# A change to a kernel

A Trainium2 kernel in Tile. Each change is traced through the code before it is run; then its result is given, and at the end why.

## The inputs

From the reference program:

~~~python
kernel_name = 'mk_cond_seq_d1_seqx_r2_a43de0'
~~~

The reference program's inputs, by name, type and shape:

~~~text
x: float32 [16, 512, 512]
cond_1024: float32 [16, 512]
mask_BxSxSx11_ik0: int32 [16, 512, 512, 11]
L0_cond_W_self: float32 [512, 1024]
L0_cond_b_self: float32 [512]
L0_cond_w_bias: float32 [11]
L0_cond_b_bias: float32 []
L0_cond_Wq: float32 [2, 512, 512]
L0_cond_bq: float32 [2, 512]
L0_cond_Wk: float32 [2, 512, 512]
L0_cond_bk: float32 [2, 512]
L0_cond_Wout: float32 [2, 16, 32, 512]
L0_cond_bout: float32 [2, 512]
~~~

## The kernel

This version passes the check below. Parts that the changes do not touch are left out, as marked.

~~~python
from contextlib import ExitStack
import concourse.bass as bass
import concourse.tile as tile
from concourse import mybir
from concourse._compat import with_exitstack
F32 = mybir.dt.float32
I32 = mybir.dt.int32
AF = mybir.ActivationFunctionType
ALU = mybir.AluOpType
AX = mybir.AxisListType
P = 128
NEG = -9000000000000000.0
@with_exitstack
def gat_kernel(
    ctx: ExitStack,
    tc: tile.TileContext,
    xT,
    xn,
    xkvT,
    qT,
    adj,
    wsT,
# ... lines 23 to 33 left out
):
    nc = tc.nc
    B, F, N = xT.shape
    NG, L = adj.shape[4], adj.shape[5]
    H, DH = 16, 32
    C = F // P
    HL = P // DH
    NT = N // P
    BM = B * NG
    S = 2 * NG
    W = H * S
    ND = NG - 1
    WD = H * 2 * ND
    R = P // HL
    ORDERED = [(2 * j + k, 2 * a + l) for j, l in ((0, 0), (1, 0), (1, 1), (0, 1)) for k in range(2) for a in range(2)]
    HA = 2
    RA = P // HA
    HH = H // HA
    UW = WD // C
    FW = W // C
    NH = N // 2
    NE = NG // 2
    HN = NH - NE
    HF = F // 2
    MW = 16
    RW = NG - MW
    SCALE = float(1.0 / DH**0.5)
    PSUM = bass.MemoryType.PSUM
    DRAM = bass.MemoryType.DRAM
    const = ctx.enter_context(tc.tile_pool(name="const", bufs=1))
    dram = ctx.enter_context(tc.tile_pool(name="dram", bufs=1, space=DRAM))
    load = ctx.enter_context(tc.tile_pool(name="load", bufs=2))
    sfp = ctx.enter_context(tc.tile_pool(name="sfp", bufs=3))
    msk = ctx.enter_context(tc.tile_pool(name="msk", bufs=2))
    acc = {}
    own = ctx.enter_context(tc.tile_pool(name="ps_own", bufs=1, space=PSUM))
    ps_v, ps_u = (own.tile([P, 512], F32, name=f"ps_{n}") for n in "vu")
    def bank(name, at=0):
        if at % C > 1:
            return (ps_u, ps_v)[at % C - 2]
        return acc["pool"].tile([P, 512], F32, tag="acc", name=name)
    ctx.enter_context(tc.manual_schedule())
    ws_v = const.tile([P, C, F], F32, name="ws_v")
    ws_s = const.tile([P, 4, 2, F // 2], F32, name="ws_s")
    qw = const.tile([P, C, B], F32, name="qw")
    bo = const.tile([P, C], F32, name="bo")
    wb_sb = const.tile([P, L], F32, name="wb_sb")
    bb_sb = const.tile([P, 1], F32, name="bb_sb")
    kvn = const.tile([P, C, BM], F32, name="kvn")
    qd = const.tile([P, 2, B], F32, name="qd")
    g01 = const.tile([P, 2, C * C, UW], F32, name="g01")
    zero = const.tile([P, P], F32, name="zero")
    cq_d = dram.tile([B, H, 2, NG], F32, name="cq_d")
    vw_d = dram.tile([2, C, BM, P], F32, name="vw_d")
    bd_d = dram.tile([C, B, 32, 2, P], F32, name="bd_d")
    g_d = dram.tile([C * C, P, B - 2, WD // C], F32, name="g_d")
    nz_d = dram.tile([B, N], F32, name="nz_d")
    xs, xns, rss, adjs, nzs, sfs, cqs, vds = {}, {}, {}, {}, {}, {}, {}, {}
    wts, outs, held, sf_ps, conds, prods, both = {}, {}, [None] * 3, {}, {}, {}, {}
    sums, us, soft_w, diffs, held_sums = {}, {}, {}, {}, {}
    gs = {b: g01[:, b] for b in range(2)}
    def load_x(b, ks):
        if b not in xs:
            own = {"tag": "x", "bufs": 3} if b % C < C - 1 else {"tag": "x3", "bufs": 1}
            xs[b] = (load if b % C < C - 1 else xsum).tile([P, C, N], F32, name=f"x{b}", **own)
        at = slice(ks[0], ks[-1] + 1)
        nc.sync.dma_start(xs[b][:, at], xT[b].rearrange("(c p) n -> p c n", p=P)[:, at])
    def load_xn(b, h):
        t = xns[b, h] = load.tile([P, 2, F], F32, tag="xn", name=f"xn{b}_{h}")
        nc.sync.dma_start(t, xn[b].rearrange("(p j) f -> p j f", j=4)[:, 2 * h : 2 * h + 2])
    def load_adj(b, h):
        if b not in adjs:
            adjs[b] = load.tile([P, C, S * L], I32, tag="adj", name=f"adj{b}", bufs=1)
        at = bass.ts(h, 2)
        nc.sync.dma_start(adjs[b][:, at], adj[b, :, at].rearrange("p t d m l -> p t (d m l)"))
    def load_cq(b):
        cqs[b] = load.tile([P, HA, FW], F32, tag="cq", name=f"cq{b}", bufs=1)
        for a in range(HA):
            nc.sync.dma_start(
                cqs[b][bass.ts(a, RA)].rearrange("p h m -> p (h m)"),
                cq_d[b : b + 1, bass.ts(a, HH)].rearrange("b h d m -> b (h d m)").partition_broadcast(RA),
            )
    def load_keys(b, n):
        at = bass.ts(n, C)
        nc.sync.dma_start(gs[b % 2][:, at], g_d[:, :, b - 2].rearrange("x p w -> p x w")[:, at])
    def load_values(b):
        vds[b] = work.tile([P, HA, 2, P], F32, tag="vd", name=f"vd{b}")
        for q in range(HL):
            nc.sync.dma_start(
                vds[b][bass.ts(q, 32)].rearrange("p c i w -> p c (i w)"),
                bd_d[bass.ts(q // HA, HA), b].rearrange("c r i w -> r c (i w)"),
            )
    def clear_blocks(_):
        nc.sync.dma_start(
            bd_d[:, :, :, 1].rearrange("c b r w -> (c b r) w").rearrange("(n p) w -> p n w", p=P),
            zero.unsqueeze(1).to_broadcast([P, C * B * 32 // P, P]),
        )
    def value_blocks():
        return bd_d.rearrange("c b r i w -> (c b) r i w"), vw_d.rearrange("d c (b m) w -> d (c b) m w", m=NG)
    def blocks(_):
        bb, vv = value_blocks()
        for d in range(2):
            nc.sync.dma_start(bb[:, bass.ts(d, MW), 0], vv[d, :, :MW])
    def shared_blocks(_):
        bb, vv = value_blocks()
        for e in range(HL):
            for d in range(2):
                at, w = e * 2 * RW + d * RW, bass.ts(e, DH)
                nc.sync.dma_start(bb[:, at : at + RW, 1, w], vv[d, :, MW:, w])
    def row_sum(b, j):
        if b not in rss:
            rss[b] = msk.tile([P, 4], F32, tag="rs", name=f"rs{b}")
        t = xns[b, j // 2]
        nc.scalar.activation(t[:, j % 2], t[:, j % 2], AF.Identity, accum_out=rss[b][:, j : j + 1])
    def row_flag(b):
        t = held[0] = msk.tile([P, 4], F32, tag="nz4", name=f"nz4_{b}")
        nc.gpsimd.tensor_scalar(t, rss[b], 0.0, 0.0, ALU.is_equal, ALU.is_equal)
    def store_nz(b):
        nc.sync.dma_start(nz_d[b].rearrange("(p j) -> p j", j=4), held[0])
    def load_nz(b):
        nzs[b] = load.tile([P, N], F32, tag="nz", name=f"nz{b}")
        nc.sync.dma_start(nzs[b], nz_d[b : b + 1].partition_broadcast(P))
    def row_sums(b):
        held_sums[b] = load.tile([P, 2, F], F32, tag="xn", name=f"rx{b}")
        t = held_sums[b][:, 0]
        nc.gpsimd.tensor_add(t, xs[b][:, 0], xs[b][:, 1])
        for k in range(2, C):
            nc.gpsimd.tensor_add(t, t, xs[b][:, k])
    def row_flags(b):
        ps = bank(f"ps_nz{b}", 3)
        t, flags = held_sums[b][:, 0], held_sums[b][:, 1, :P]
        for q in range(HL):
            nc.tensor.matmul(
                ps[bass.ts(q, 32), :P], ones[:, :32], t[:, bass.ts(q, P)], start=True, stop=True,
            )
        nc.vector.tensor_scalar(flags, ps[:, :P], 0.0, None, ALU.not_equal)
        nc.sync.dma_start(
            nz_d[b].rearrange("(q n) -> q n", q=HL), flags.rearrange("(q r) n -> q r n", r=32)[:, 0]
        )
    def half(l):
        return slice(l * NH + NE, (l + 1) * NH)
    def self_feat(b, f, h, parts, to=None):
        for i, ks in parts:
            if (i, ks[0]) == (0, 0):
                if (f, h) == (0, 0):
                    new_self(b)
                held[0] = bank(f"ps_sf{b}_{f}{h}") if to is None else to
            for k in ks:
                for a in range(HA):
                    nc.tensor.matmul(
                        held[0][bass.ts(a, RA), bass.ds(i * HN, HN)],
                        ws_v[:, k, bass.ds((2 * f + i) * P + a * RA, RA)], xs[b][:, k, half(h)],
                        start=(i, k) == (0, 0), stop=k == C - 1, skip_group_check=True,
                    )
            if (i, ks[-1]) == (1, C - 1):
                sf_ps[b, f, h] = held[0]
    def self_copy(b, f, h):
        ps = sf_ps.pop((b, f, h))
        for i in range(2):
            nc.vector.scalar_tensor_tensor(
                sfs[b][:, 2 * f + i, half(h)], nzs[b][:, half(h)], qw[:, 2 * f + i, b : b + 1],
                ps[:, bass.ts(i, HN)], ALU.mult, ALU.add,
            )
    def weight_sums():
        (a11, a12), (a21, a22) = [[ws_v[:, 2 * j : 2 * j + 2, bass.ts(i, HF)] for j in range(2)] for i in range(2)]
        s1, s2, s3, s4 = (ws_s[:, i] for i in range(4))
        nc.gpsimd.tensor_add(s1, a21, a22)
        nc.gpsimd.tensor_sub(s2, s1, a11)
        nc.gpsimd.tensor_sub(s3, a11, a21)
        nc.gpsimd.tensor_sub(s4, a12, s2)
    def new_self(b):
        sfs[b] = sfp.tile([P, C, N], F32, tag="sf", name=f"sf{b}")
        nc.scalar.copy(
            sfs[b].rearrange("p c (l n) -> p c l n", l=2)[:, :, :, :NE],
            kvn[:, :, bass.ts(b, NG)].rearrange("p c (l n) -> p c l n", l=2),
        )
    def x_block(b, j, l):
        return xs[b][:, 2 * j : 2 * j + 2, half(l)]
    def x_sum(b, n):
        t = sums[b, n] = xsum.tile([P, 2, HN], F32, tag=f"t{n}", name=f"t{b}_{n}")
        one, two = {
            1: lambda: (x_block(b, 0, 1), x_block(b, 0, 0)),
            2: lambda: (x_block(b, 1, 1), sums[b, 1]),
            3: lambda: (x_block(b, 1, 1), x_block(b, 0, 1)),
            4: lambda: (x_block(b, 1, 0), sums[b, 2]),
        }[n]()
        nc.gpsimd.tensor_sub(t, one, two)
    def side(t):
        return t[:, : 2 * HN].rearrange("p (i n) -> p i n", i=2)
    def feature_product(b, n):
        w, x = {
            1: ((0, 0), lambda: x_block(b, 0, 0)),
            2: ((0, 1), lambda: x_block(b, 1, 0)),
            3: (3, lambda: x_block(b, 1, 1)),
            4: ((1, 1), lambda: sums[b, 4]),
            5: (0, lambda: sums[b, 1]),
            6: (1, lambda: sums[b, 2]),
            7: (2, lambda: sums[b, 3]),
        }[n]
        x = x()
        to = ps_v if n in (2, 3, 5) else ps_u
        for i in range(2):
            for k in range(2):
                for a in range(HA):
                    at = i * P + a * RA
                    if isinstance(w, tuple):
                        lhs = ws_v[:, 2 * w[1] + k, bass.ds(w[0] * HF + at, RA)]
                    else:
                        lhs = ws_s[:, w, k, bass.ds(at, RA)]
                    nc.tensor.matmul(
                        to[bass.ts(a, RA), bass.ts(i, HN)], lhs, x[:, k],
                        start=(n, i, k) == (1, 0, 0), stop=k == 1, skip_group_check=True,
                    )
    def feature_copy(b, n):
        t = us[b, n] = xsum.tile([P, 2, HN], F32, tag=f"f{n}", name=f"f{b}_{n}")
        nc.scalar.copy(t, side(ps_u))
    def feature_second(b):
        t = us[b, 2] = xsum.tile([P, 2, HN], F32, tag="f2", name=f"f{b}_2")
        for i in range(2):
            nc.vector.scalar_tensor_tensor(
                t[:, i], nzs[b][:, half(1)], qd[:, i, b : b + 1], ps_u[:, bass.ts(i, HN)], ALU.mult, ALU.add
            )
    def feature_third(b):
        for i in range(2):
            nc.vector.scalar_tensor_tensor(
                sfs[b][:, 2 + i, half(0)], nzs[b][:, half(0)], qw[:, 2 + i, b : b + 1],
                ps_u[:, bass.ts(i, HN)], ALU.mult, ALU.add,
            )
    def feature_seed(b, f):
        for i in range(2):
            nc.scalar.activation(
                ps_v[:, bass.ts(i, HN)], nzs[b][:, half(f)], AF.Copy, scale=qw[:, 2 * f + i, b : b + 1]
            )
    def feature_join(b, f, l, n):
        nc.vector.tensor_add(sfs[b][:, 2 * f : 2 * f + 2, half(l)], side(ps_v), us.pop((b, n)))
    def label_sums(b):
        if b not in prods:
            prods[b] = msk.tile([P, C * S, L + 1], F32, tag="prod", name=f"prod{b}", bufs=1)
        return prods[b]
    def labels(b, rows=slice(0, C * S)):
        return adjs[b].rearrange("p t (m l) -> p (t m) l", l=L)[:, rows]
    def first_mask_mul(h):
        rows = bass.ts(h, 2 * S)
        p = label_sums(0)[:, rows, :L]
        nc.scalar.copy(p, labels(0, rows))
        nc.gpsimd.tensor_mul(p, p, wb_sb.unsqueeze(1).to_broadcast([P, 2 * S, L]))
    def first_mask_count(h):
        rows = bass.ts(h, 2 * S)
        mask_count(0, rows)
        mask_bias(0, rows)
    def first_mask_sum(h):
        mask_sum(0, bass.ts(h, 2 * S))
    def mask_mul(b):
        for l in range(L):
            nc.scalar.activation(label_sums(b)[:, :, l], labels(b)[:, :, l], AF.Copy, scale=wb_sb[:, l : l + 1])
    def mask_count(b, rows=slice(0, C * S)):
        if b not in conds:
            conds[b] = msk.tile([P, C * S], F32, tag="cond", name=f"cond{b}", bufs=1)
        nc.vector.tensor_reduce(conds[b][:, rows], labels(b, rows), AX.X, ALU.add)
    def mask_bias(b, rows=slice(0, C * S)):
        nc.gpsimd.tensor_scalar(label_sums(b)[:, rows, L], conds[b][:, rows], 0.0, NEG, ALU.is_le, ALU.mult)
    def mask_sum(b, rows=slice(0, C * S)):
        if rows.start == 0:
            sums[b, "mask"] = msk.tile([P, C * S], F32, tag="add", name=f"add{b}", bufs=1)
        nc.vector.tensor_reduce(sums[b, "mask"][:, rows], prods[b][:, rows], AX.X, ALU.add)
    def mask_spread(b, units=(0, 1), halves=range(HA)):
        at = slice(units[0], units[-1] + 1)
        if b not in both:
            both[b] = msk.tile([P, 2, C, S], F32, tag="both", name=f"both{b}")
        for a in halves:
            for g in range(HA):
                to = both[b].rearrange("p i (y x) m -> p i y x m", x=HA)[bass.ts(a, RA), at, :, g]
                of = sums[b, "mask"].rearrange("p (i y m) -> p i y m", i=2, m=S)[bass.ts(g, RA), at]
                nc.scalar.copy(to, of)
    def grid(t):
        return t.rearrange("p b (x s) -> p (b x) s", s=NH)[:, :, :FW]
    def by_head(t):
        return t.rearrange("p j (e m) -> p j e m", m=S)
    def mask_of(b, i):
        return both[b][:, i].unsqueeze(2).to_broadcast([P, C, HL, S])
    def over_groups(t):
        return t.unsqueeze(1).to_broadcast([P, C, FW])
    def key_block(b, n):
        return gs[b % 2][:, bass.ts(n, C)].rearrange("p (k a) w -> p k a w", a=HA)
    def self_block(b, i, j):
        return sfs[b][:, 2 * j : 2 * j + 2, bass.ts(i, NH)]
    def key_sum(b, n):
        t = sums[b, "t", n] = xsum.tile([P, 2, HA, UW], F32, tag=f"k{n}", name=f"k{b}_{n}")
        op, one, two = {
            2: (nc.gpsimd.tensor_add, lambda: key_block(b, 3), lambda: key_block(b, 0)),
            1: (nc.gpsimd.tensor_sub, lambda: key_block(b, 2), lambda: sums[b, "t", 2]),
            4: (nc.gpsimd.tensor_sub, lambda: key_block(b, 1), lambda: sums[b, "t", 2]),
        }[n]
        op(t, one(), two())
    def self_sum(b, n):
        t = sums[b, "s", n] = xsum.tile([P, 2, NH], F32, tag=f"s{n}", name=f"s{b}_{n}")
        op, one, two = {
            1: (nc.gpsimd.tensor_add, lambda: self_block(b, 1, 0), lambda: self_block(b, 1, 1)),
            2: (nc.gpsimd.tensor_sub, lambda: sums[b, "s", 1], lambda: self_block(b, 0, 0)),
            3: (nc.gpsimd.tensor_sub, lambda: self_block(b, 0, 0), lambda: self_block(b, 1, 0)),
            4: (nc.gpsimd.tensor_sub, lambda: self_block(b, 0, 1), lambda: sums[b, "s", 2]),
        }[n]
        op(t, one(), two())
    def score_product(b, n):
        rows, keys, to = {
            1: (lambda: self_block(b, 0, 0), lambda: key_block(b, 0), ps_a),
            2: (lambda: self_block(b, 0, 1), lambda: key_block(b, 1), ps_w),
            3: (lambda: sums[b, "s", 4], lambda: key_block(b, 2), ps_e),
            4: (lambda: self_block(b, 1, 1), lambda: sums[b, "t", 4], ps_a),
            5: (lambda: sums[b, "s", 1], lambda: sums[b, "t", 1], ps_e),
# ... lines 344 to 346 left out
        rows, keys, to = rows(), keys(), grid(to).rearrange("p j (x m) -> p j x m", m=NG)
# ... lines 348 to 355 left out
    def seed_scores(b):
        nc.scalar.copy(grid(ps_a), over_groups(cqs[b][:, 0]))
    def seed_masks(b):
        nc.scalar.copy(by_head(grid(ps_w)), mask_of(b, 0))
    def seed_rest(b):
        nc.scalar.copy(grid(ps_e), over_groups(diffs[b]))
    def bias_difference(b):
        t = diffs[b] = load.tile([P, FW], F32, tag="cqd", name=f"cqd{b}", bufs=1)
        nc.gpsimd.tensor_sub(t, cqs[b][:, 1], cqs[b][:, 0])
    def score_part(b, n):
        return xsum.tile([P, C, FW], F32, tag=f"u{n}", name=f"u{b}_{n}")
    def first_part(b):
        us[b, "1"] = score_part(b, 1)
        nc.scalar.copy(us[b, "1"], grid(ps_a))
    def masked_part(b, n):
        us[b, str(n)] = score_part(b, n)
        nc.vector.tensor_add(by_head(us[b, str(n)]), by_head(grid(ps_a)), mask_of(b, n - 2))
    def unit(b, i, l):
        t = soft_w[b, i, l] = soft.tile([P, C, FW], F32, tag=f"s{i}{l}", name=f"s{b}_{i}{l}", bufs=1)
        if (i, l) == (1, 0):
            nc.vector.tensor_add(by_head(t), by_head(grid(ps_a)), mask_of(b, 1))
        else:
            n, of = {(0, 0): ("1", ps_w), (0, 1): ("2", ps_e), (1, 1): ("3", ps_e)}[i, l]
            nc.vector.tensor_add(t, grid(of), us.pop((b, n)))
    def rows_of(b, i, l):
        return soft_w[b, i, l].rearrange("p j (x m) -> p (j x) m", m=NG)
    def maximum(i, l):
        bank, at = {(0, 0): (ps_w, 0), (1, 0): (ps_a, 0), (1, 1): (ps_a, 1), (0, 1): (ps_e, 0)}[i, l]
        return bank[:, 0, bass.ds(FW + at * 32, 32)]
    def unit_max(b, i, l):
        nc.vector.tensor_reduce(maximum(i, l), rows_of(b, i, l), AX.X, ALU.max)
    def unit_sub(b, i, l):
        t = rows_of(b, i, l)
        nc.vector.tensor_sub(t, t, maximum(i, l).unsqueeze(2).to_broadcast([P, 32, NG]))
    def unit_exp(b, i, l):
        t = soft_w[b, i, l].rearrange("p j w -> p (j w)")
        nc.scalar.activation(t, t, AF.Exp)
    def unit_sum(b, i, l):
        sm = us[b, "sum", i, l] = soft.tile([P, 32], F32, tag=f"sm{i}{l}", name=f"sm{b}_{i}{l}", bufs=1)
        nc.vector.tensor_reduce(sm, rows_of(b, i, l), AX.X, ALU.add)
        nc.vector.reciprocal(sm, sm)
    def unit_normal(b, i, l):
        t = rows_of(b, i, l)
        nc.gpsimd.tensor_mul(t, t, us.pop((b, "sum", i, l)).unsqueeze(2).to_broadcast([P, 32, NG]))
    def unit_turn(b, i, l):
        if b not in wts:
            wts[b] = work.tile([P, 2, HA, W], F32, tag="wt", name=f"wt{b}", bufs=2)
        t = rows_of(b, i, l)
        nc.vector.transpose(wts[b][:, i, l, : W * 4 // 5], t[:, :, :MW])
        nc.vector.transpose(wts[b][:, i, l, W * 4 // 5 :], t[:, :, MW:])
    def turned(t):
        return t.rearrange("p (x g n) -> p g x n", g=HA, n=32)
    def out_banks(a, c):
        return (ps_w, ps_e)[a][:, :, bass.ts(c, NH)].rearrange("p g (x n) -> p g x n", n=32)
    def seed_out(b, a):
        for c in range(HA):
            n = a * HA + c
            nc.scalar.activation(out_banks(a, c), turned(sfs[b][:, n]), AF.Identity, bias=bo[:, n : n + 1])
# ... lines 414 to 416 left out
        def mm(q, c, to, lhs, rhs):
            a, g = q // HA, q % HA
            nc.tensor.matmul(
                (ps_w, ps_e)[a][to, g, bass.ts(c, NH)].rearrange("p (i j n) -> p i j n", i=2, n=32), lhs, rhs,
                start=False, stop=True, skip_group_check=True,
            )
        def head_run(c):
            for e in range(HL):
                for q in range(HL):
                    r = bass.ts(q, 32)
                    mm(q, c, bass.ts(e, DH), vds[b][r, c, 0, bass.ts(e, DH)], heads[r, :, c, :, e])
# ... lines 428 to 433 left out
    def relu(b, a):
        outs[b, a] = work.tile([P, HA, N], F32, tag=f"o{a}", name=f"o{b}_{a}")
        for c in range(HA):
            nc.scalar.activation(turned(outs[b, a][:, c]), out_banks(a, c), AF.Relu)
    def residual(b, c):
        t = outs[b, c // HA][:, c % HA]
        nc.gpsimd.tensor_add(t, t, xs[b][:, c])
    def store(b, c):
        nc.sync.dma_start(out[b, bass.ts(c, P)], outs[b, c // HA][:, c % HA])
    with tc.tile_pool(name="setup", bufs=1) as sp, tc.tile_pool(
        name="ps_acc", bufs=2, space=PSUM
    ) as acc["pool"], tc.tile_pool(name="ps_s", bufs=2, space=PSUM) as ps_s:
        wo_sb = sp.tile([P, 2, C, F], F32, name="wo_sb")
        kvT = sp.tile([P, C, BM], F32, name="kvT")
        wq_sb = sp.tile([P, 2, C, F], F32, name="wq_sb")
        khD = sp.tile([P, 2 * C, B * ND], F32, name="khD")
        q_sb = sp.tile([P, C, B], F32, name="q_sb")
        sel = sp.tile([P, B], F32, name="sel")
        bs_sb = sp.tile([P, C], F32, name="bs_sb")
        bk_sb = sp.tile([P, 2, C], F32, name="bk_sb")
        bq_sb = sp.tile([P, 2, C], F32, name="bq_sb")
        bo_sb = sp.tile([P, 2, C], F32, name="bo_sb")
        bqw = sp.tile([P, 2, C], F32, name="bqw")
        bqbd = sp.tile([P, 2, C, DH], F32, name="bqbd")
        ones = sp.tile([P, P], F32, name="ones")
        br_sb = load.tile([P, N], F32, tag="nz", name="br_sb")
        ws_q = load.tile([P, C, F], F32, tag="x", name="ws_q", bufs=3)
        wk_sb = [sfp.tile([P, C, F], F32, tag="sf", name=f"wk{d}") for d in range(2)]
        with tc.tile_pool(name="setup_k", bufs=1) as sk:
            xkv = sk.tile([P, C, BM], F32, name="xkv")
            nzk = sk.tile([P, BM], F32, name="nzk")
            rsk = sk.tile([P, BM], F32, name="rsk")
            nc.vector.memset(ones, 1.0)
            ps_q = ps_s.tile([P, 2, 512], F32, tag="s", name="ps_q4")
            nc.vector.memset(ps_q[:, 0], 0.0)
            nc.vector.memset(bqbd, 0.0)
            nc.gpsimd.memset(zero, 0.0)
            nc.gpsimd.memset(sel, 0.0)
            for k in range(C):
                nc.gpsimd.affine_select(
                    out=sel, in_=sel, pattern=[[-1, B]], compare_op=ALU.not_equal, fill=1.0,
                    base=-k * DH, channel_multiplier=1,
                )
            warm = bank("ps_warm")
            for _ in range(7):
                nc.tensor.matmul(warm[:, :P], ones, ones, start=True, stop=True)
            def rows(sb, src, queue=nc.sync):
                queue.dma_start(sb, src.rearrange("(c p) f -> p c f", p=P))
            def kv_rows(k, queue=nc.sync):
                rows(xkv[:, k : k + 1], xkvT[bass.ts(k, P)])
                rows(ws_v[:, k : k + 1], wsT[bass.ts(k, P)], queue)
            def key_columns(d, h):
                at = bass.ts(h, HF)
                nc.sync.dma_start(wk_sb[d][:, :, at], wkT[d].rearrange("(c p) f -> p c f", p=P)[:, :, at])
            def query_rows(d, l):
                nc.sync.dma_start(
                    wq_sb[:, d].rearrange("p (a l) f -> p a l f", l=2)[:, :, l],
                    wq[d].rearrange("(a l p) f -> p a l f", l=2, p=P)[:, :, l],
                )
# ... lines 493 to 517 left out
            load_adj(0, 1)
            nc.gpsimd.tensor_add(rsk, xkv[:, 0], xkv[:, 1])
            for k in range(2, C):
                nc.gpsimd.tensor_add(rsk, rsk, xkv[:, k])
            kv_ps = [bank(f"ps_kv{fc}", fc) for fc in range(C)]
            def kv_terms(fc, k):
                for a in range(HL):
                    nc.tensor.matmul(
                        kv_ps[fc][bass.ts(a, R), :BM], ws_v[:, k, bass.ds(fc * P + a * R, R)], xkv[:, k],
                        start=(k == 0), stop=(k == C - 1),
                    )
            for k in range(3):
                for fc in range(C):
                    kv_terms(fc, k)
            for k in range(C):
                nc.tensor.matmul(
                    ps_q[bass.ds(k * DH, B), 0], q_sb[:, k], ws_q[:, k], start=True, stop=True
                )
            q4 = sk.tile([P, F], F32, name="q4")
            nc.scalar.copy(q4, ps_q[:, 0])
            ps = ps_s.tile([P, 2, 512], F32, tag="s", name="ps_q")
            counts = ps[:, 1, P : P + BM]
            nc.tensor.matmul(counts, ones, rsk, start=True, stop=True)
            nc.vector.tensor_scalar(nzk, counts, 0.0, None, ALU.not_equal)
            kv_terms(0, 3)
            for c in range(C):
                nc.tensor.matmul(
                    ps[:, c % 2, c // 2 * B : (c // 2 + 1) * B], q4[:, bass.ts(c, P)], sel,
                    start=True, stop=True,
                )
            nc.vector.tensor_copy(
                qw.rearrange("p (i a) b -> p a i b", a=2),
                ps[:, :, : 2 * B].rearrange("p a (i b) -> p a i b", b=B),
            )
            for fc in range(1, C):
                kv_terms(fc, 3)
            qps = []
            for fc in range(C):
                qp = sk.tile([P, B, NG], F32, tag="qp", name=f"qp{fc}", bufs=4)
                engine = nc.gpsimd if fc else nc.vector
                engine.tensor_mul(
                    qp, nzk.rearrange("p (b m) -> p b m", m=NG),
                    qw[:, fc].unsqueeze(2).to_broadcast([P, B, NG]),
                )
                qps.append(qp.rearrange("p b m -> p (b m)"))
                nc.vector.scalar_tensor_tensor(
                    kvT[:, fc], kv_ps[fc][:, :BM], bs_sb[:, fc : fc + 1], qps[fc], ALU.add, ALU.add
                )
            for fc in (2, 0, 1, 3):
                nc.vector.tensor_add(kvn[:, fc], kv_ps[fc][:, :BM], qps[fc])
            nc.gpsimd.tensor_sub(qd, qw[:, :2], qw[:, 2:])
            row_sums(0)
            def key_rows(d, jc):
                n = (0, 2, 1, 3).index(jc)
                if (d, n) == (0, 0):
                    ps = ps_s.tile([P, 2, 512], F32, tag="s", name="ps_k")[:, 0]
# ... lines 574 to 582 left out
                kh0 = msk.tile([P, B], F32, tag="kh0", name=f"kh0{d}{jc}", bufs=4)
# ... lines 584 to 589 left out
            def bias_terms(d, c):
                t = sp.tile([P, F], F32, tag="full", name=f"bqt{d}{c}", bufs=2)
                nc.vector.scalar_tensor_tensor(
                    t, wq_sb[:, d, c], 1.0, br_sb, ALU.mult, ALU.mult, accum_out=bqw[:, d, c : c + 1],
                )
            def biases():
                nc.vector.tensor_add(bqw, bqw, bq_sb)
                for hl in range(HL):
                    nc.vector.tensor_scalar(
                        bqbd[bass.ts(hl, DH), :, :, hl], bqw[bass.ts(hl, DH)], SCALE, None, ALU.mult
                    )
                nc.vector.tensor_add(bo, bo_sb[:, 0], bo_sb[:, 1])
                nc.vector.tensor_add(bo, bo, bs_sb)
        with tc.tile_pool(name="setup_g", bufs=4) as sg:
            def bias_scores(d):
# ... lines 605 to 610 left out
                if d == 0:
                    stages["c"] = load.tile([P, 2, F], F32, tag="xn", name="c")
# ... lines 613 to 626 left out
            def values(t, ds, k):
# ... lines 628 to 637 left out
                if k == C - 1:
                    v = sp.tile([P, F], F32, tag="full", name=f"v{t}{ds[0]}", bufs=2)
# ... lines 640 to 646 left out
            def weight_differences(hg):
                low, high = (wq_sb[:, :, hg, bass.ts(j, HF)] for j in range(2))
                nc.gpsimd.tensor_sub(low, high, low)
            def keys(runs):
                pairs = [ps_s.tile([P, 2, 512], F32, tag="s", name=f"ps_g{runs[0]}{i}") for i in range(2)]
# ... lines 652 to 665 left out
                for at_g, d, lo, hi in runs:
                    n = (hi - lo) * ND
                    if at_g not in stages:
                        stages[at_g] = sg.tile([P, B - 2, HL, 2, ND], F32, tag="st", name=f"st{at_g}")
                    st = stages[at_g]
                    for half in range(2):
                        of = pairs[half][:, :, at : at + n].rearrange("p h (b m) -> p h b m", m=ND)
                        to = st[:, max(lo - 2, 0) : hi - 2, bass.ts(half, 2), d].rearrange("p b h m -> p h b m")
                        evictions = [(to, of[:, :, max(2 - lo, 0) :])]
                        if lo == 0:
                            to = g01[:, :, at_g].rearrange("p b (h d m) -> p h b d m", d=2, m=ND)
                            evictions.append((to[:, bass.ts(half, 2), :, d], of[:, :, :2]))
                        for to, of in evictions:
                            if half == 0:
                                nc.scalar.activation(to, of, AF.Copy, scale=SCALE)
                            else:
                                nc.vector.tensor_scalar(to, of, SCALE, None, ALU.mult)
                    at += n
                    if d == 1 and hi == B:
                        nc.sync.dma_start(g_d[at_g], st)
            def self_step(b, f, h, i, k):
                self_feat(b, f, h, ((i, (k,)),), ps_v if (f, h) == (0, 1) else ps_u)
                if (i, k) == (1, C - 1):
                    self_copy(b, f, h)
            steps = {
# ... lines 691 to 694 left out
                "s": [
                    (self_step, (0, f, h, i, k)) for f, h in ((0, 0), (0, 1), (1, 1))
                    for i in range(2) for k in range(C)
                ],
# ... lines 699 to 701 left out
            plan = "bvv nvv vv lccw vv ssss ssss vv vv ssss ssss vvn vv lww wsss sssss".split()
            blocks_of = [(at_g, d, i) for at_g in range(C * C) for d in range(2) for i in range(B)]
            NB = -(-len(blocks_of) * ND // 512)
# ... lines 705 to 707 left out
            for n in range(NB):
                runs = []
                for at_g, d, i in blocks_of[n * len(blocks_of) // NB : (n + 1) * len(blocks_of) // NB]:
                    if runs and runs[-1][:2] == (at_g, d):
                        runs[-1] = (at_g, d, runs[-1][2], i + 1)
                    else:
                        runs.append((at_g, d, i, i + 1))
                bursts.append(runs)
            rest = [(d, 2 * a + l) for l in range(2) for d in range(2) for a in range(2)]
            first = None
            for n, runs in enumerate(bursts):
                for i in range(len(rest)):
                    if i < (4 if n == 0 else 1) or any((d, ORDERED[at_g][1]) == rest[0] for at_g, d, _, _ in runs):
                        key_rows(*rest.pop(0))
                keys(runs)
                if rest:
                    for d in range(2):
                        bias_terms(d, (0, 2, 1, 3)[n])
                    continue
                first = n if first is None else first
                for kind in plan[n - first] if n - first < len(plan) else ():
                    f, args = steps[kind].pop(0)
                    f(*args)
                if n in (5, 6):
# ... lines 732 to 739 left out
                if n == 10:
                    row_sums(1)
                if n == 12:
                    weight_sums()
# ... lines 744 to 753 left out
    ps_loop = ctx.enter_context(tc.tile_pool(name="ps_loop", bufs=1, space=PSUM))
    xsum = ctx.enter_context(tc.tile_pool(name="xsum", bufs=1))
    soft = ctx.enter_context(tc.tile_pool(name="soft", bufs=1))
    work = ctx.enter_context(tc.tile_pool(name="work", bufs=1))
    ps_a, ps_w, ps_e = (ps_loop.tile([P, 2, 512], F32, name=f"ps_{n}") for n in "awe")
# ... lines 759 to 815 left out
    def plain_grid(i, js):
        if i == 0:
            return part(grid(ps_a), js)
        t = (ps_u, ps_v)[js[0] // 2].rearrange("p (x s) -> p x s", s=NH)[:, :, :FW]
        return t[:, js[0] % 2 : js[-1] % 2 + 1]
    def fourth_keys():
        t = ends["keys"] = xsum.tile([P, 2, HA, UW], F32, tag="k2", name="k_last")
        nc.gpsimd.tensor_sub(t, key_block(last, 2), key_block(last, 3))
    def full_bias(i, l, tag):
        t = ends["full", i, l] = xsum.tile([P, C, FW], F32, tag=tag, name=f"full{i}{l}")
        nc.gpsimd.tensor_add(by_head(t), by_head(over_groups(cqs[last][:, l])), mask_of(last, i))
    def seed_plain(i, l, js=range(C)):
        nc.scalar.copy(plain_grid(i, js), part(ends["full", i, l], js))
# ... lines 829 to 841 left out
    def part(t, js):
        return t[:, js[0] : js[-1] + 1]
    def plain_max(i, l, js=range(C)):
        if (i, l) not in ends:
            ends[i, l] = soft.tile([P, C, FW], F32, tag=f"s{i}{l}", name=f"last{i}{l}", bufs=1)
            ends["max", i, l] = soft.tile([P, C, 2 * HL], F32, tag=f"sm{i}{l}", name=f"max{i}{l}", bufs=1)
        of = plain_grid(i, js).rearrange("p j (x m) -> p j x m", m=NG)
        mx = part(ends["max", i, l], js)
        nc.vector.tensor_reduce(mx, of, AX.X, ALU.max)
        to = part(ends[i, l], js).rearrange("p j (x m) -> p j x m", m=NG)
        nc.vector.tensor_sub(to, of, mx.unsqueeze(3).to_broadcast([P, len(js), 2 * HL, NG]))
    def plain_exp(i, l, js=range(C)):
        t = part(ends[i, l], js).rearrange("p j w -> p (j w)")
        nc.scalar.activation(t, t, AF.Exp)
    def plain_rows(i, l, js):
        return part(ends[i, l], js).rearrange("p j (x m) -> p (j x) m", m=NG)
    def plain_sum(i, l, js=range(C)):
        sm = part(ends["max", i, l], js).rearrange("p j x -> p (j x)")
        nc.vector.tensor_reduce(sm, plain_rows(i, l, js), AX.X, ALU.add)
        nc.vector.reciprocal(sm, sm)
    def plain_normal(i, l, js=range(C), engine=nc.gpsimd):
        t = plain_rows(i, l, js)
        sm = part(ends["max", i, l], js).rearrange("p j x -> p (j x)")
        engine.tensor_mul(t, t, sm.unsqueeze(2).to_broadcast([P, len(js) * 2 * HL, NG]))
    def plain_turn(i, l, js=range(C)):
        if last not in wts:
            wts[last] = work.tile([P, 2, HA, W], F32, tag="wt", name=f"wt{last}", bufs=2)
        t, to = plain_rows(i, l, js), wts[last][:, i, l]
        nc.vector.transpose(to[:, js[0] * P : (js[-1] + 1) * P], t[:, :, :MW])
        nc.vector.transpose(to[:, W * 4 // 5 :][:, js[0] * 32 : (js[-1] + 1) * 32], t[:, :, MW:])
    def end_banks(a, c, i):
        if c == 0:
            return [(ps_w, ps_e)[a][:, :, :NH].rearrange("p g (x n) -> p g x n", n=32)]
        if i == 0:
            return [(ps_w, ps_e)[a][:, :, bass.ds(NH, P)].rearrange("p g (x n) -> p g x n", n=32)]
        if a == 0:
            return [ps_a[:, :, :P].rearrange("p g (x n) -> p g x n", n=32)]
        return [t[:, :P].rearrange("p (g x n) -> p g x n", g=1, n=32) for t in (ps_u, ps_v)]
    def end_parts(a, c, i, t):
        of = turned(t[:, a * HA + c])
        of = of if c == 0 else of[:, :, bass.ts(i, C)]
        banks = end_banks(a, c, i)
        return zip(banks, [of] if len(banks) == 1 else [of[:, :1], of[:, 1:]])
    def end_sum(n):
        if "sum" not in ends:
            ends["sum"] = load.tile([P, C, N], F32, tag="x", name="end_sum", bufs=3)
        nc.gpsimd.tensor_add(ends["sum"][:, n], sfs[last][:, n], xs[last][:, n])
    def seed_end(a, c, i=0):
        n = a * HA + c
        for to, of in end_parts(a, c, i, ends["sum"] if c else sfs[last]):
            nc.scalar.activation(to, of, AF.Identity, bias=bo[:, n : n + 1])
# ... lines 893 to 896 left out
        def mm(q, to, lhs, rhs):
            a, g = q // HA, q % HA
            bank = ((ps_u, ps_v)[g] if a else ps_a[:, g]) if lo else (ps_w, ps_e)[a][:, g]
            nc.tensor.matmul(
                bank[to, bass.ds(NH * (c - lo), n * P)].rearrange("p (i j n) -> p i j n", i=n, n=32),
                lhs, rhs, start=False, stop=True, skip_group_check=True,
            )
# ... lines 904 to 910 left out
    def end_out():
        if "out" not in ends:
            ends["out"] = load.tile([P, C, N], F32, tag="x", name="end_out", bufs=3)
        return ends["out"]
    def rectified(to, of, x):
        for g in range(HA):
            nc.vector.scalar_tensor_tensor(to[:, g], of[:, g], 0.0, x[:, g], ALU.max, ALU.add)
    def end_both():
        t, x = (turned(t[:, HA]) for t in (end_out(), xs[last]))
        rectified(t, end_banks(1, 0, 0)[0], x)
    def end_max(a, i):
        parts = [end_parts(a, 1, i, t) for t in (end_out(), xs[last])]
        for (of, to), (_, x) in zip(*parts):
            nc.vector.tensor_max(to, of, x)
    def end_relu():
        for of, to in end_parts(0, 0, 0, end_out()):
            nc.scalar.activation(to, of, AF.Relu)
    def end_add():
        t = end_out()[:, 0]
        nc.gpsimd.tensor_add(t, t, xs[last][:, 0])
    def end_store(a, c, at, queue):
        n = a * HA + c
        queue.dma_start(out[last, bass.ts(n, P), at], end_out()[:, n, at])
    def new_outs(b):
        if (b, 0) not in outs:
            t = sfp.tile([P, C, N], F32, tag="sf", name=f"o{b}")
            for a in range(HA):
                outs[b, a] = t[:, bass.ts(a, HA)]
    def out_both(b, a, c):
        new_outs(b)
        rectified(turned(outs[b, a][:, c]), out_banks(a, c), turned(xs[b][:, a * HA + c]))
    def out_relu(b, a, c):
        new_outs(b)
        nc.scalar.activation(turned(outs[b, a][:, c]), out_banks(a, c), AF.Relu)
    instead = {
        "T2": fourth_keys, "T1": lambda: full_bias(0, 0, "u1"), "T4": lambda: full_bias(1, 0, "u2"), "S1": lambda: [end_sum(n) for n in (1, 3)],
        "seedA": lambda: seed_plain(0, 0), "cqd": lambda: None,
    }
    with tc.manual_schedule():
# ... lines 950 to 956 left out
        self_feat(0, 1, 0, ((0, range(C)),), ps_v)
        for n, t in enumerate(t[:, g] for t in (ps_a, ps_w, ps_e) for g in range(2)):
            none = zero.bitcast(mybir.dt.bfloat16)[bass.ts(n % HL, 32), :P]
            nc.tensor.matmul(
                t.rearrange("p (x n) -> p x n", n=P), none,
                none.unsqueeze(1).to_broadcast([32, C, P]), start=True, stop=True,
            )
        self_feat(0, 1, 0, ((1, range(C)),), ps_v)
        self_copy(0, 1, 0)
# ... lines 966 to 970 left out
        for name, b in steady:
            if b == last and name in instead:
                instead[name]()
            elif 0 <= b < B and (name, b) not in made:
                steps[name](b)
        def go(names):
            for name in names.split():
                name, back = name.split(":")
                steps[name](last - int(back))
# ... lines 980 to 1051 left out
def kernel(**inputs):
# ... lines 1053 to 1059 left out
    B, N, F = x.shape
    NG = 20
    NE, NH = NG // 2, N // 2
    order = np.r_[:NE, NG : NH + NE, NE:NG, NH + NE : N]
    def chunked(a):
        return np.moveaxis(a.reshape(*a.shape[:-1], F // P, P), -1, 0)
# ... lines 1066 to 1086 left out
    for name, a in host.items():
        a = np.ascontiguousarray(a)
        arrays[f"in_{name}"] = a
        args.append(nc.dram_tensor(f"in_{name}", a.shape, mybir.dt.from_np(a.dtype), kind="ExternalInput").ap())
    args.append(nc.dram_tensor("out_T", (B, F, N), F32, kind="ExternalOutput").ap())
# ... lines 1092 to 1097 left out
~~~

## The check

Each version is built for the chip and then run in the instruction-level simulator with its race detector on. The run must end, and the outputs must be finite and agree with the reference within bounds. A version can fail by a data race, a semaphore race, a deadlock, NaN or inf, wrong values, a read of memory that it has not written, or a refusal by the build. The simulator fills memory that was never written with NaN and refuses most reads of bytes that still belong to an earlier tile. Tile gives a tile its slot at its first write; tiles of one tag take their slots in the order in which the code first writes them, while other ready work may be reordered; a deadlock over slots is found when the kernel is built. The race detector takes semaphore waits and drains, with what follows from them, as order. Queue order serves between TensorE's matmuls and transposes, except in the row-tile case below; on another engine it does not order a compute instruction's write after an earlier compute instruction's read, whatever the distance. It also counts as data races, when nothing orders them, two engines on one PSUM bank and 32-partition quadrant, reads included; two matmuls from different row tiles of one tiling mode into one bank and quadrant; and two Pool instructions in which different Q7 cores both read or both write the same 16 partitions, the cores being counted from each operand's start partition. A wait on an engine's compute instruction covers its earlier compute instructions. Most reads of SBUF or PSUM bytes last written under another tensor's name are refused, padding included.

## Change 1, to the kernel above

~~~diff
--- before.py
+++ after.py
@@ -5,6 +5,7 @@
 from concourse._compat import with_exitstack
 F32 = mybir.dt.float32
 I32 = mybir.dt.int32
+BF16 = mybir.dt.bfloat16
 AF = mybir.ActivationFunctionType
 ALU = mybir.AluOpType
 AX = mybir.AxisListType
@@ -75,12 +76,12 @@
     ctx.enter_context(tc.manual_schedule())
     ws_v = const.tile([P, C, F], F32, name="ws_v")
     ws_s = const.tile([P, 4, 2, F // 2], F32, name="ws_s")
-    qw = const.tile([P, C, B], F32, name="qw")
+    qw = const.tile([P, C, 32], F32, name="qw")
     bo = const.tile([P, C], F32, name="bo")
     wb_sb = const.tile([P, L], F32, name="wb_sb")
     bb_sb = const.tile([P, 1], F32, name="bb_sb")
     kvn = const.tile([P, C, BM], F32, name="kvn")
-    qd = const.tile([P, 2, B], F32, name="qd")
+    qd = const.tile([P, 2, 32], F32, name="qd")
     g01 = const.tile([P, 2, C * C, UW], F32, name="g01")
     zero = const.tile([P, P], F32, name="zero")
     cq_d = dram.tile([B, H, 2, NG], F32, name="cq_d")
@@ -89,8 +90,8 @@
     g_d = dram.tile([C * C, P, B - 2, WD // C], F32, name="g_d")
     nz_d = dram.tile([B, N], F32, name="nz_d")
     xs, xns, rss, adjs, nzs, sfs, cqs, vds = {}, {}, {}, {}, {}, {}, {}, {}
-    wts, outs, held, sf_ps, conds, prods, both = {}, {}, [None] * 3, {}, {}, {}, {}
-    sums, us, soft_w, diffs, held_sums = {}, {}, {}, {}, {}
+    wts, outs, held, conds, prods, both = {}, {}, [None] * 3, {}, {}, {}
+    sums, us, soft_w, diffs, held_sums, early = {}, {}, {}, {}, {}, {}
     gs = {b: g01[:, b] for b in range(2)}
     def load_x(b, ks):
         if b not in xs:
@@ -172,28 +173,6 @@
         )
     def half(l):
         return slice(l * NH + NE, (l + 1) * NH)
-    def self_feat(b, f, h, parts, to=None):
-        for i, ks in parts:
-            if (i, ks[0]) == (0, 0):
-                if (f, h) == (0, 0):
-                    new_self(b)
-                held[0] = bank(f"ps_sf{b}_{f}{h}") if to is None else to
-            for k in ks:
-                for a in range(HA):
-                    nc.tensor.matmul(
-                        held[0][bass.ts(a, RA), bass.ds(i * HN, HN)],
-                        ws_v[:, k, bass.ds((2 * f + i) * P + a * RA, RA)], xs[b][:, k, half(h)],
-                        start=(i, k) == (0, 0), stop=k == C - 1, skip_group_check=True,
-                    )
-            if (i, ks[-1]) == (1, C - 1):
-                sf_ps[b, f, h] = held[0]
-    def self_copy(b, f, h):
-        ps = sf_ps.pop((b, f, h))
-        for i in range(2):
-            nc.vector.scalar_tensor_tensor(
-                sfs[b][:, 2 * f + i, half(h)], nzs[b][:, half(h)], qw[:, 2 * f + i, b : b + 1],
-                ps[:, bass.ts(i, HN)], ALU.mult, ALU.add,
-            )
     def weight_sums():
         (a11, a12), (a21, a22) = [[ws_v[:, 2 * j : 2 * j + 2, bass.ts(i, HF)] for j in range(2)] for i in range(2)]
         s1, s2, s3, s4 = (ws_s[:, i] for i in range(4))
@@ -210,7 +189,7 @@
     def x_block(b, j, l):
         return xs[b][:, 2 * j : 2 * j + 2, half(l)]
     def x_sum(b, n):
-        t = sums[b, n] = xsum.tile([P, 2, HN], F32, tag=f"t{n}", name=f"t{b}_{n}")
+        t = sums[b, n] = place(b, "t", n)
         one, two = {
             1: lambda: (x_block(b, 0, 1), x_block(b, 0, 0)),
             2: lambda: (x_block(b, 1, 1), sums[b, 1]),
@@ -218,9 +197,15 @@
             4: lambda: (x_block(b, 1, 0), sums[b, 2]),
         }[n]()
         nc.gpsimd.tensor_sub(t, one, two)
+    def place(b, kind, n):
+        if b:
+            return xsum.tile([P, 2, HN], F32, tag=f"{kind}{n}", name=f"{kind}{b}_{n}")
+        if kind not in early:
+            early[kind] = sfp.tile([P, C, N], F32, tag="sf", name=f"early_{kind}")
+        return side(early[kind][:, n - 1])
     def side(t):
         return t[:, : 2 * HN].rearrange("p (i n) -> p i n", i=2)
-    def feature_product(b, n):
+    def feature_product(b, n, starts=(1,), sides=range(2)):
         w, x = {
             1: ((0, 0), lambda: x_block(b, 0, 0)),
             2: ((0, 1), lambda: x_block(b, 1, 0)),
@@ -232,7 +217,7 @@
         }[n]
         x = x()
         to = ps_v if n in (2, 3, 5) else ps_u
-        for i in range(2):
+        for i in sides:
             for k in range(2):
                 for a in range(HA):
                     at = i * P + a * RA
@@ -242,8 +227,14 @@
                         lhs = ws_s[:, w, k, bass.ds(at, RA)]
                     nc.tensor.matmul(
                         to[bass.ts(a, RA), bass.ts(i, HN)], lhs, x[:, k],
-                        start=(n, i, k) == (1, 0, 0), stop=k == 1, skip_group_check=True,
+                        start=n in starts and (i, k) == (0, 0), stop=k == 1, skip_group_check=True,
                     )
+    def feature_early(n, f, l):
+        t = us[0, n] = place(0, "f", n)
+        for i in range(2):
+            nc.vector.scalar_tensor_tensor(
+                t[:, i], nzs[0][:, half(l)], qw[:, 2 * f + i, :1], ps_u[:, bass.ts(i, HN)], ALU.mult, ALU.add
+            )
     def feature_copy(b, n):
         t = us[b, n] = xsum.tile([P, 2, HN], F32, tag=f"f{n}", name=f"f{b}_{n}")
         nc.scalar.copy(t, side(ps_u))
@@ -448,7 +439,7 @@
         wq_sb = sp.tile([P, 2, C, F], F32, name="wq_sb")
         khD = sp.tile([P, 2 * C, B * ND], F32, name="khD")
         q_sb = sp.tile([P, C, B], F32, name="q_sb")
-        sel = sp.tile([P, B], F32, name="sel")
+        mean = sp.tile([P, P], BF16, name="mean")
         bs_sb = sp.tile([P, C], F32, name="bs_sb")
         bk_sb = sp.tile([P, 2, C], F32, name="bk_sb")
         bq_sb = sp.tile([P, 2, C], F32, name="bq_sb")
@@ -465,15 +456,10 @@
             rsk = sk.tile([P, BM], F32, name="rsk")
             nc.vector.memset(ones, 1.0)
             ps_q = ps_s.tile([P, 2, 512], F32, tag="s", name="ps_q4")
-            nc.vector.memset(ps_q[:, 0], 0.0)
+            nc.vector.memset(ps_q[:, 0, :P], 0.0)
             nc.vector.memset(bqbd, 0.0)
             nc.gpsimd.memset(zero, 0.0)
-            nc.gpsimd.memset(sel, 0.0)
-            for k in range(C):
-                nc.gpsimd.affine_select(
-                    out=sel, in_=sel, pattern=[[-1, B]], compare_op=ALU.not_equal, fill=1.0,
-                    base=-k * DH, channel_multiplier=1,
-                )
+            nc.gpsimd.memset(mean, 1.0 / 32)
             warm = bank("ps_warm")
             for _ in range(7):
                 nc.tensor.matmul(warm[:, :P], ones, ones, start=True, stop=True)
@@ -529,27 +515,27 @@
             for k in range(3):
                 for fc in range(C):
                     kv_terms(fc, k)
+            ps = ps_s.tile([P, 2, 512], F32, tag="s", name="ps_q")
+            BQ = BM // HL
+            for q in range(HL):
+                nc.tensor.matmul(
+                    ps[bass.ts(q, 32), 0, :BQ], ones[:, :32], rsk[:, bass.ts(q, BQ)], start=True, stop=True
+                )
+            flags = sk.tile([P, BQ], BF16, name="flags")
+            nc.vector.tensor_scalar(flags, ps[:, 0, :BQ], 0.0, None, ALU.not_equal)
             for k in range(C):
-                nc.tensor.matmul(
-                    ps_q[bass.ds(k * DH, B), 0], q_sb[:, k], ws_q[:, k], start=True, stop=True
-                )
-            q4 = sk.tile([P, F], F32, name="q4")
-            nc.scalar.copy(q4, ps_q[:, 0])
-            ps = ps_s.tile([P, 2, 512], F32, tag="s", name="ps_q")
-            counts = ps[:, 1, P : P + BM]
-            nc.tensor.matmul(counts, ones, rsk, start=True, stop=True)
-            nc.vector.tensor_scalar(nzk, counts, 0.0, None, ALU.not_equal)
-            kv_terms(0, 3)
-            for c in range(C):
-                nc.tensor.matmul(
-                    ps[:, c % 2, c // 2 * B : (c // 2 + 1) * B], q4[:, bass.ts(c, P)], sel,
-                    start=True, stop=True,
-                )
-            nc.vector.tensor_copy(
-                qw.rearrange("p (i a) b -> p a i b", a=2),
-                ps[:, :, : 2 * B].rearrange("p a (i b) -> p a i b", b=B),
-            )
-            for fc in range(1, C):
+                for a in range(HL):
+                    nc.tensor.matmul(
+                        ps_q[bass.ds(a * DH, B), 0, :P].rearrange("p (c x) -> p c x", x=DH), q_sb[:, k],
+                        ws_q[:, k].rearrange("p (c a x) -> p a c x", a=HL, x=DH)[:, a],
+                        start=(k == 0), stop=(k == C - 1),
+                    )
+            nc.vector.transpose(qw.rearrange("p c x -> p (c x)"), ps_q[:, 0, :P])
+            for q in range(HL):
+                r = bass.ts(q, 32)
+                nc.tensor.matmul(ps[:, 1, bass.ts(q, BQ)], mean[r], flags[r], start=True, stop=True)
+            nc.scalar.copy(nzk, ps[:, 1, :BM])
+            for fc in range(C):
                 kv_terms(fc, 3)
             qps = []
             for fc in range(C):
@@ -557,7 +543,7 @@
                 engine = nc.gpsimd if fc else nc.vector
                 engine.tensor_mul(
                     qp, nzk.rearrange("p (b m) -> p b m", m=NG),
-                    qw[:, fc].unsqueeze(2).to_broadcast([P, B, NG]),
+                    qw[:, fc, :B].unsqueeze(2).to_broadcast([P, B, NG]),
                 )
                 qps.append(qp.rearrange("p b m -> p (b m)"))
                 nc.vector.scalar_tensor_tensor(
@@ -683,23 +669,24 @@
                     at += n
                     if d == 1 and hi == B:
                         nc.sync.dma_start(g_d[at_g], st)
-            def self_step(b, f, h, i, k):
-                self_feat(b, f, h, ((i, (k,)),), ps_v if (f, h) == (0, 1) else ps_u)
-                if (i, k) == (1, C - 1):
-                    self_copy(b, f, h)
+            def features(n):
+                if n == 1:
+                    new_self(0)
+                feature_product(0, n, (1, 2, 5))
+                if n in (2, 3, 5):
+                    feature_join(0, *{2: (0, 0, 1), 5: (1, 1, 3), 3: (0, 1, 2)}[n])
+                else:
+                    feature_early(*{1: (1, 0, 0), 6: (2, 0, 1), 7: (3, 1, 1)}[n])
             steps = {
                 "b": [(biases, ())],
                 "c": [(bias_scores, (d,)) for d in range(2)],
                 "n": [(row_flags, (b,)) for b in range(2)],
                 "l": [(load_nz, (b,)) for b in range(2)],
-                "s": [
-                    (self_step, (0, f, h, i, k)) for f, h in ((0, 0), (0, 1), (1, 1))
-                    for i in range(2) for k in range(C)
-                ],
+                "f": [(features, (n,)) for n in (1, 2, 6, 7, 5, 3)],
                 "v": [(values, (t, (d,), k)) for t in range(2) for d in range(2) for k in range(C)],
                 "w": [(values, (2, (0, 1), k)) for k in range(C)],
             }
-            plan = "bvv nvv vv lccw vv ssss ssss vv vv ssss ssss vvn vv lww wsss sssss".split()
+            plan = "bvv nvv vv lccw vv f f nvv lvv f f vv vv ww fw f".split()
             blocks_of = [(at_g, d, i) for at_g in range(C * C) for d in range(2) for i in range(B)]
             NB = -(-len(blocks_of) * ND // 512)
             while any((n + 1) * len(blocks_of) // NB - n * len(blocks_of) // NB > 512 // ND for n in range(NB)):
@@ -723,6 +710,11 @@
                 if rest:
                     for d in range(2):
                         bias_terms(d, (0, 2, 1, 3)[n])
+                    if n == 1:
+                        weight_sums()
+                    if n in (2, 3):
+                        for m in (2 * n - 3, 2 * n - 2):
+                            x_sum(0, m)
                     continue
                 first = n if first is None else first
                 for kind in plan[n - first] if n - first < len(plan) else ():
@@ -737,10 +729,8 @@
                 if n == 9:
                     first_mask_sum(0)
                     load_cq(0)
-                if n == 10:
+                if n == 8:
                     row_sums(1)
-                if n == 12:
-                    weight_sums()
                 if 9 < n < 12:
                     mask_spread(0, (0,), (n - 10,))
                 if n == 13:
@@ -954,15 +944,15 @@
         key_sum(0, 1)
         self_sum(0, 3)
         key_sum(0, 4)
-        self_feat(0, 1, 0, ((0, range(C)),), ps_v)
+        feature_product(0, 4, (), (0,))
         for n, t in enumerate(t[:, g] for t in (ps_a, ps_w, ps_e) for g in range(2)):
-            none = zero.bitcast(mybir.dt.bfloat16)[bass.ts(n % HL, 32), :P]
+            none = zero.bitcast(BF16)[bass.ts(n % HL, 32), :P]
             nc.tensor.matmul(
                 t.rearrange("p (x n) -> p x n", n=P), none,
                 none.unsqueeze(1).to_broadcast([32, C, P]), start=True, stop=True,
             )
-        self_feat(0, 1, 0, ((1, range(C)),), ps_v)
-        self_copy(0, 1, 0)
+        feature_product(0, 4, (), (1,))
+        feature_third(0)
         steady = [(name, period - back) for period in range(-3, last) for name, back in order]
         for step, ahead in moved:
             if step in steady:
~~~

### Trace

1. The hunks in order.
- `BF16` alias added.
- `qw` and `qd` widen from B to 32 columns.
- `sf_ps` leaves and `early` arrives.
- `self_feat` and `self_copy` are removed.
- `x_sum` takes its tile from `place`, which for b=0 carves rows of `early[kind]`, pool `sfp`, tag "sf", 3 slots.
- `feature_product` gains `starts` and `sides`; it writes `ps_u` and `ps_v`.
- `feature_early` is new: VectorE reads `ps_u` and writes `early["f"]`.
- `sel` becomes `mean` (bf16, 1/32); the memset of `ps_q` shrinks to `[:, 0, :P]`.
- The setup block computes `flags` through `ps[:, 0]`, `qw` through `ps_q` and a VectorE transpose, and `nzk` through four matmuls into `ps[:, 1]`.
- `qw[:, fc, :B]` in `qp`.
- `features`, a new `plan`, new `x_sum(0, m)` calls, and moved `weight_sums` and `row_sums(1)`.
- The tail uses `feature_product(0, 4, ...)` and `feature_third(0)`.

2. Constants. H=16 and DH=32 give HL=4 and R=32. `row_sums` adds `[P, N]` slices into an `[P, F]` row, and `flags` covers HL·P = 512 nodes, so N=F=512 and C=4. NG=20 gives NH=256, NE=10, HN=246, 2·HN=492 ≤ 512. `values` runs over t=0..2 and the passing `counts = ps[:, 1, P : P + BM]` needs BM ≤ 384; B=16 gives BM=320, and with ND=19 there are 512 blocks and NB=19, raised to 20 by the `while` line (27 > 26). B=16 is an inference. BQ = BM // 4 = 80.

3. The `flags` matmuls. For q=0..3 the output is `ps[bass.ts(q, 32), 0, :BQ]`, lhsT is `ones[:, :32]` (128 partitions from 0) and rhs is `rsk[:, ts(q, BQ)]`. All four use the full 128 rows and differ only in column tile, each in its own quadrant with `start=True`. Different column tiles may share a bank on disjoint partitions, and zero regions go by bank and quadrant. VectorE then reads 128 × 80 values, all written by those four matmuls, and writes bf16 into SBUF. Quadrant q holds 0/1 flags of columns 80q..80q+79.

4. The `qw` path. For k=0..3 and a=0..3 the output is `ps_q[ds(a * DH, B), 0, :P]`, partitions 32a..32a+15, 128 columns as (c, x). At k=0 each a opens its own quadrant with `start`, so no group clears another's bits. For k=1..3 each accumulates. Does the transpose read unwritten PSUM? It reads `ps_q[:, 0, :P]` over 128 partitions; partitions 32a+16..32a+31 are covered by `nc.vector.memset(ps_q[:, 0, :P], 0.0)`, and `start` clears bits, not data.

5. Values of `qw`. The VectorE transpose works on 32×32 blocks: `qw[32a + x, c, b] = ps_q[32a + b, 32c + x]`. The rhs column is feature c·128 + a·32 + x by `"p (c a x) -> p a c x"`, so partition 32a+x of chunk c holds that feature for batch b. Columns B..31 receive zeros, so `tensor_sub(qd, qw[:, :2], qw[:, 2:])` reads 32 written columns with matching shapes.

6. The `mean` matmuls, run by hand.
`r = bass.ts(q, 32)`
`nc.tensor.matmul(ps[:, 1, bass.ts(q, BQ)], mean[r], flags[r], start=True, stop=True)`
- q=0: operands at SBUF partitions 0..31, K=32, M=128, output partitions 0..127, columns 0..79 of bank `ps[:, 1]`.
- q=1: operands at 32..63, columns 80..159, same bank, all four quadrants.
- q=2: operands at 64..95, columns 160..239.
- q=3: operands at 96..127, columns 240..319.
The values are sound: 32 rows × (1/32, exact in bf16) × flag gives the flag. Each `start` clears the bank's bits but leaves the earlier columns' data, and nothing accumulates. `nc.scalar.copy(nzk, ps[:, 1, :BM])` reads 320 written columns.

7. Are these four writes ordered? The Trainium skill, "TensorE: Matmul & The Clock Gate", states that the row of a tile position comes from the partition where lhsT and rhs start. The four matmuls therefore sit in row tiles 0, 32, 64 and 96 of one tiling mode (32 rows × 128 columns), and matmuls in distinct row groups run concurrently. The Trainium skill, "PSUM — Partial Sum Buffer", states that different row tiles cannot write one bank at the same time, that software has to synchronise them, and that disjoint columns of the same bank and quadrant still collide.

8. Does any line supply that order? The loop body holds the matmul alone. All four wait on the same producers, `flags` from VectorE and `mean` from GpSimd, and those waits are met before q=0; none of them follows the completion of q=0. Between two TensorE instructions Tile gives queue order only, and the check excludes queue order across row tiles. The pair q=0, q=1 writes bank `ps[:, 1]` on quadrants 0..3 with nothing between them. The unchanged zeroing loop shows the contrast: `bass.ts(n % HL, 32)` changes row tile, but each n writes its own bank `t[:, g]`. The removed `counts` matmul was one full-row instruction. This is a bank conflict on every schedule.

9. Slots of tag "sf" (3), since a deadlock would be found at the build. `wk0` and `wk1` hold two. `early["t"]` is first written at n=2 and takes the third. With `rest` of 8, bursts pop 4, 1, 1, 1, 1, so `rest` is non-empty through n=3 and `first`=4, which agrees with `(0, 2, 1, 3)[n]`. `features(1)` at n=9 writes `sf0` and `early["f"]`; both `wk` tiles are last read, as far as printed, by `key_rows` up to n=4, so both slots can be released. `early["f"]` is last read in `features(3)`, and `early["t"]` at the tail product 4. The later "sf" allocations and `key_rows` lie partly in lines left out. The printed lines show no cycle.

10. The plan counts. v: 2+2+2+2+2+2+2+2 = 16, w: 1+2+1 = 4, f: 6, n: 2, l: 2, c: 2, b: 1, all equal to the list lengths. The plan has 16 entries, n=4..19, inside NB=20. `row_sums(1)` at n=8 precedes the second "n" at entry 7 (n=11). `load_nz(0)` at entry 3 precedes the first "f" at entry 5. `x_sum` runs m=1,2 at n=2 and m=3,4 at n=3, so `sums[0, 2]` exists before m=4.

11. The product algebra. `ps_v`: M2 (start) joins U1 into block (0,0); M5 (start) joins U3 into (1,1); M3 adds onto M5 and joins U2 into (0,1). `start` falls on (i,k)=(0,0) for both a, clearing each half's quadrants; side i=1 then overwrites on clear bits. All are full-row matmuls. `bank(..., 3)` in `row_flags(1)` is `ps_v`, used at n=11 after `features(2)` has joined at n=10 and before M5 restarts the bank, so `ps_u` keeps its running sum.

12. Space. `q4` and `sel` leave, `flags`, `mean` and the wider `qw`, `qd` add well under 1 KiB per partition; the early tiles reuse slots.

13. Weighing. The value paths, the PSUM bits, the reads and the plan counts all close. The slot question closes on the printed lines. The four `mean` matmuls of steps 6 to 8 write one bank and the same quadrants from four row tiles without a semaphore, early in setup and on every schedule. The version is expected to build and then be stopped by the race detector at the second of those matmuls, as a PSUM bank conflict.

Verdict before the run: it fails with a data race (chance of passing: 7 in 100).

### Result

The version failed with a data race.

~~~text
PsumBankConflict: PSUM bank conflict (core 0): PE WRITE(ps_q_224) and the earlier PE WRITE(ps_q_224) both use PSUM bank 7, partitions 0-31, and nothing orders them: the earlier instruction is PE instruction #77 and engine PE is only synchronized with PE instructions through #59. PSUM collision: two Tensor Engine matmuls from different row tiles (stationary operands at SBUF partitions 0 and 32, tiling mode 32x128) write the same PSUM bank quadrant (partitions 0-127 and 0-127) without ordering. The PE array runs different row tiles of one tiling mode concurrently; on trn2 this is NRT error 1004 (PSUM_COLLISION) at 4 or more fp32 columns per matmul and silently wrong sums at 1-2 columns.
Prior Instruction I-248 :  PE Matmult wait:S[DVE_49]>=4 out=[dt.float32@ps_q_224_set+512:[[1024, 128], [1, 80]]] in=[dt.bfloat16@flags_229_set:[[80, 32], [1, 80]], dt.bfloat16@mean_105_set:[[128, 32], [1, 128]]] start_tensor_calc=True stop_tensor_calc=True tile_size=(32, 128) tile_position=(0, 0) ldweights=False 
Current Instruction I-249 :  PE Matmult out=[dt.float32@ps_q_224_set+592:[[1024, 128], [1, 80]]] in=[dt.bfloat16@flags_229_set+2560:[[80, 32], [1, 80]], dt.bfloat16@mean_105_set+4096:[[128, 32], [1, 128]]] start_tensor_calc=True stop_tensor_calc=True tile_size=(32, 128) tile_position=(32, 0) ldweights=False 
~~~

## Trying a fix

Steps 6 to 8 found this: I-248 and I-249 are the `mean` matmuls q=0 and q=1, at `tile_position` (0, 0) and (32, 0), both writing `ps[:, 1]` in bank 7, columns 0..79 and 80..159. A block-diagonal `flags` lets one 128-row matmul replace all four.

~~~diff
--- before.py
+++ after.py
@@ -461,4 +461,6 @@
             nc.gpsimd.memset(zero, 0.0)
             nc.gpsimd.memset(mean, 1.0 / 32)
+            flags = sk.tile([P, BM], BF16, name="flags")
+            nc.gpsimd.memset(flags, 0.0)
             warm = bank("ps_warm")
             for _ in range(7):
@@ -522,6 +524,9 @@
                     ps[bass.ts(q, 32), 0, :BQ], ones[:, :32], rsk[:, bass.ts(q, BQ)], start=True, stop=True
                 )
-            flags = sk.tile([P, BQ], BF16, name="flags")
-            nc.vector.tensor_scalar(flags, ps[:, 0, :BQ], 0.0, None, ALU.not_equal)
+            for q in range(HL):
+                r = bass.ts(q, 32)
+                nc.vector.tensor_scalar(
+                    flags[r, bass.ts(q, BQ)], ps[r, 0, :BQ], 0.0, None, ALU.not_equal
+                )
             for k in range(C):
                 for a in range(HL):
@@ -532,7 +537,5 @@
                     )
             nc.vector.transpose(qw.rearrange("p c x -> p (c x)"), ps_q[:, 0, :P])
-            for q in range(HL):
-                r = bass.ts(q, 32)
-                nc.tensor.matmul(ps[:, 1, bass.ts(q, BQ)], mean[r], flags[r], start=True, stop=True)
+            nc.tensor.matmul(ps[:, 1, :BM], mean, flags, start=True, stop=True)
             nc.scalar.copy(nzk, ps[:, 1, :BM])
             for fc in range(C):
~~~

One matmul contracts all 128 partitions. In each column only the quadrant holding its flag is nonzero, so 32 × 1/32 × flag remains exact and no second row tile writes the bank. `flags` grows from 160 to 640 bytes per partition, below the 2048 that `q4` gave back. The remaining risk is a later fault the early stop hid, in the transpose, the "sf" slots or the new `plan`; the printed lines show none. Chance of passing: 71 in 100.

The patched version passed the check.

The pass confirms that one full-row matmul into `ps[:, 1]` leaves no conflict there and that the values stay within bounds; it shows nothing of a chip, where the patched version was not run. The patch cures the fault. It gives up the four separate row tiles and splits one `tensor_scalar` into four, and the bf16 flags and `mean` stay. The printed lines show no second place to mend.

## Why change 1 failed

The Trainium skill, "PSUM — Partial Sum Buffer", gives the rule: different row tiles may not write one bank and quadrant together, disjoint columns included, and software must synchronise them. Before the change `counts` was one full-row matmul, so no such pair existed.

A chip would meet the fault too (not run): that page reports error 1004 from 4 fp32 columns per matmul, and these write 80.

The trace in hindsight. Steps 7 and 8 decided it, and they hold: the row tile follows the operands' start partition, and q=0 and q=1 write one bank with queue order only. The message's 80 columns confirm BQ = 80 and BM = 320, hence B = 16, which step 2 had only inferred. Step 9 rested on the left-out lines of `key_rows` and the later "sf" allocations, and step 10 on the inferred NB = 20. The patched version leaves the slots, the plan and the products of steps 9 to 11 unchanged, which settles those doubts for the check.

To carry over. When matmuls of one tiling mode take their operands from different row tiles, as in a loop that slices both at partitions 32q, check whether the outputs share a PSUM bank and quadrant with nothing ordering the writes: disjoint columns do not help. Ways out are a bank for each row tile, a semaphore wait between the writes, or one matmul over all 128 rows with zeros selecting the slice.
